# A change to a kernel

A Trainium2 kernel in raw Bass. Each change is traced through the code before it is run; then its result is given, and at the end why.

## The inputs

From the reference program:

~~~python
kernel_name = 'mk_pixart_seq_d2_seqx_r4_19f760'
~~~

The reference program's inputs, by name, type and shape:

~~~text
x: float32 [64, 128, 256]
cond_1024: float32 [64, 256]
ctx_1024: float32 [64, 128, 256]
L0_xcond_w_ada: float32 [256, 2304]
L0_xcond_b_ada: float32 [2304]
L0_xcond_w_qkv: float32 [256, 768]
L0_xcond_b_qkv: float32 [768]
L0_xcond_w_so: float32 [256, 256]
L0_xcond_b_so: float32 [256]
L0_xcond_w_q: float32 [256, 256]
L0_xcond_b_q: float32 [256]
L0_xcond_w_kv: float32 [256, 512]
L0_xcond_b_kv: float32 [512]
L0_xcond_w_co: float32 [256, 256]
L0_xcond_b_co: float32 [256]
L0_xcond_w_m1: float32 [256, 2048]
L0_xcond_b_m1: float32 [2048]
L0_xcond_w_m2: float32 [1024, 256]
L0_xcond_b_m2: float32 [256]
L1_xcond_ln_gamma: float32 [256]
L1_xcond_ln_beta: float32 [256]
L1_xcond_Wq: float32 [256, 256]
L1_xcond_Wk: float32 [256, 256]
L1_xcond_Wv: float32 [256, 256]
L1_xcond_router_W: float32 [768, 3]
L1_xcond_router_b: float32 [3]
L1_xcond_e_w1: float32 [3, 768, 512]
L1_xcond_e_b1: float32 [3, 512]
L1_xcond_e_w2: float32 [3, 512, 256]
L1_xcond_e_b2: float32 [3, 256]
L1_xcond_gate_w1: float32 [768, 256]
L1_xcond_gate_b1: float32 [256]
L1_xcond_gate_w2: float32 [256, 256]
L1_xcond_gate_b2: float32 [256]
L1_xcond_out_w: float32 [256, 256]
L1_xcond_out_b: float32 [256]
~~~

## The kernel

This version passes the check below. Parts that the changes do not touch are left out, as marked.

~~~python
from contextlib import ExitStack
import concourse.bass as bass
from concourse import mybir
import numpy as np
F32 = mybir.dt.float32
BF16 = mybir.dt.bfloat16
ACT = mybir.ActivationFunctionType
ALU = mybir.AluOpType
AX = mybir.AxisListType
P = 128
C = 256
KC = C // P
G = 4
T = G * P
H = 16
D = C // H
HID = 1024
E = 3
RH = 2 * C
EC = E * RH // P
MC = HID // P
# ... lines 22 to 38 stand in the diff
    + [("evidence", i) for i in range(2 * E)] + [("evidence_gate", 0), ("evidence_router", 0)]
    + [("e2_out", i) for i in range(EC // 2)]
)
UNITS = 2 * G
# ... lines 43 to 45 left out
def with_next(steps, at):
    out = list(steps)
    for step, i in zip([("ln", 3), ("turn_next", 0), ("turn_next", 1), ("ctx_next", 0), ("ctx_next", 1)], at):
        out.insert(i, step)
    return out
STAGE_A = (
    [("q", 1), ("k", 1), ("first_scores", 0)]
    + attention_steps(0)
    + [("k", 2), ("project", 1), ("v", 2), ("residual", 1), ("ln", 2), ("turn_x", 2), ("q", 2),
       ("first_scores", UNITS)]
    + with_next(attention_steps(1), (12, 19, 22, 26, 29))
    + [("v_next", 0), ("project", 2), ("v_next", 1), ("residual", 2)]
)
STAGE_B = (
    [("lnb", 3), ("turn_b", 3)]
    + [(s, m) for m in range(MC) for s in ("mlp_a", "mlp_b")]
    + [("mlp_down", i) for i in range(MC)]
    + [("residual_b", 0), ("lnb", 4), ("turn_b", 4), ("query", 0), ("query", 1), ("match", 0), ("normalise", 0)]
# ... lines 64 to 90 left out
def uses(names, banks, fixed=None):
    count, out, i = {b: 0 for b in banks}, {}, 0
    for name in names:
        if fixed and name in fixed:
            b = fixed[name]
        else:
            b = banks[i % len(banks)]
            i += 1
        out[name] = (b, count[b])
        count[b] += 1
    return out
# ... lines 102 to 119 stand in the diff
)
def per_group(use, b):
    return sum(v[0] == b for v in use.values())
# ... lines 123 to 130 left out
def program(nc, t, out):
    B = t["x"].shape[0]
    NG = B // G
    ctx = ExitStack()
    with ctx:
        def sb(name, shape, kind=F32):
            return ctx.enter_context(nc.sbuf_tensor(name, shape, kind))
        ident = sb("ident", [P, P])
        w_qkv = sb("w_qkv", [P, KC, 3 * C])
        w_so = sb("w_so", [P, KC, C])
        w_q = sb("w_q", [P, KC, C])
        w_kv = sb("w_kv", [P, KC, 2 * C])
        w_co = sb("w_co", [P, KC, C])
        w_m1 = sb("w_m1", [P, KC, 2 * HID])
        w_m2 = sb("w_m2", [P, MC, C])
        w_query = sb("w_query", [P, KC, C])
        w_r = sb("w_r", [P, 2 * KC, 32])
        w_e1 = sb("w_e1", [P, 2 * KC, E * RH])
        w_g1 = sb("w_g1", [P, 2 * KC, C])
# ... lines 150 to 163 stand in the diff
        beta = sb("beta", [P, KC])
        head_mask = sb("head_mask", [P, 2])
        b_v = sb("b_v", [P, 2, C])
        b_k = sb("b_k", [P, 2, 2, KC])
        with ExitStack() as early:
            def st(name, shape, kind=F32):
                return early.enter_context(nc.sbuf_tensor(name, shape, kind))
# ... lines 171 to 176 stand in the diff
            e1_anchor = st("e1_anchor", [P, KC, E * RH])
            condT = st("condT", [P, KC, B])
            b_e1 = st("b_e1", [P, EC + 2])
            b_r = st("b_r", [E, 1])
            w_ada = st("w_ada", [P, KC, 9 * C])
# ... lines 182 to 186 left out
            e2 = st("e2", [P, EC, C])
            eb2T = st("eb2T", [P, KC, E])
            out_b3 = st("out_b3", [3 * 32, C])
# ... lines 190 to 196 stand in the diff
            siluT = st("siluT", [P, KC, B])
            b_ada = st("b_ada", [P, 18])
# ... lines 199 to 202 left out
        hB = sb("hB", [P, KC, T])
        z = sb("z", [P, 2, T])
        th = sb("th", [P, 2, T])
        hidden = sb("hidden", [P, EC + 2, T])
        x2 = sb("x2", [P, G, C])
        x1 = sb("x1", [P, G, C])
# ... lines 209 to 211 left out
        ctxT_a = sb("ctxT_a", [P, KC, T])
        hT = sb("hT", [P, KC, T])
# ... lines 214 to 221 stand in the diff
        neg_max = sb("neg_max", [P, 2, 8])
        left = sb("left", [P, 4, P])
# ... lines 224 to 243 left out
        x_in = sb("x_in", [P, G, C])
        ctx_a = sb("ctx_a", [P, G, C])
        xn = sb("xn", [P, G, C])
# ... lines 247 to 251 left out
        bank = [ctx.enter_context(nc.psum_tensor(f"bank{i}", [P, T], F32)) for i in range(4, 8)]
        bank = {i + 4: b for i, b in enumerate(bank)}
        score = ctx.enter_context(nc.psum_tensor("score", [P, 2, 8, P], F32))
        def sem(name):
            return ctx.enter_context(nc.semaphore(name))
# ... lines 257 to 259 left out
        s_fill, s_drain = sem("s_fill"), sem("s_drain")
        s_cond, s_qkv, s_x, s_out = sem("s_cond"), sem("s_qkv"), sem("s_x"), sem("s_out")
        s_const, s_dve, s_act, s_ready = sem("s_const"), sem("s_dve"), sem("s_act"), sem("s_ready")
        names = ("filled4 filled5 filled6 filled7 drained4 drained5 drained6 drained7 "
# ... lines 264 to 270 stand in the diff
        now = [0]
        def use_a(name, i, r=None):
            r = now[0] if r is None else r
            b, n = (A_USE_LAST if r == NG - 1 else A_USE)[name, i]
            return (b, n) if b in (6, 7) else (b, r * A_COUNT[b] + n)
        def use_b(name, i, r=None):
# ... lines 277 to 287 stand in the diff
            return a.rearrange("(m p) -> p m", p=P)
        e_w1 = t["L1_xcond_e_w1"]
# ... lines 290 to 295 left out
        def _(sp):
            sp.dma_start(cond[:, :], t["cond_1024"]).then_inc(s_cond, 16)
            for dst, name in ((Wq, "Wq"), (Wk, "Wk"), (Wv, "Wv")):
                sp.dma_start(dst[:, :, :], rows(t[f"L1_xcond_{name}"])).then_inc(s_qkv, 16)
            for dst, name in ((out_w, "out_w"), (w_g2, "gate_w2")):
                sp.dma_start(dst[:, :, :], rows(t[f"L1_xcond_{name}"])).then_inc(s_fold, 16)
            for e in range(E):
                sp.dma_start(e2[:, 4 * e:4 * e + 4, :], rows(t["L1_xcond_e_w2"][e])).then_inc(s_fold, 16)
            n_small = 0
            for dst, src in [
                (b_ada[:, :], cols(t["L0_xcond_b_ada"])),
                (b_e1[:, 0:EC], t["L1_xcond_e_b1"].rearrange("e (m p) -> p (e m)", p=P)),
# ... lines 308 to 315 stand in the diff
                (eb2T[:, 1, :], t["L1_xcond_e_b2"].rearrange("e (k p) -> p k e", p=P)[:, 1, :]),
# ... lines 317 to 326 stand in the diff
            assert n_small == N_SMALL
            sp.dma_start(w_ada[:, :, :], rows(t["L0_xcond_w_ada"])).then_inc(s_ada, 16)
            sp.dma_start(x_in[:, :, :], x_d[0]).then_inc(s_x, 16)
            for dst, name in ((w_qkv, "w_qkv"), (w_so, "w_so"), (w_q, "w_q"), (w_kv, "w_kv"), (w_co, "w_co")):
                sp.dma_start(dst[:, :, :], rows(t[f"L0_xcond_{name}"])).then_inc(s_main_a, 16)
            sp.dma_start(ctx_a[:, :, :], ctx_d[0]).then_inc(s_group, 16)
            sp.dma_start(g1_raw[:, :, :], g_w1[:, KC:, :]).then_inc(s_anchor, 16)
            sp.dma_start(r_raw[:, :, :], r_w[:, KC:, :]).then_inc(s_anchor, 16)
            for e, src in enumerate(e1_part(2)):
                sp.dma_start(e1_anchor[:, :, e * RH:(e + 1) * RH], src).then_inc(s_anchor, 16)
            for e, src in enumerate(e1_part(1)):
                sp.dma_start(e1_ev[:, :, e * RH:(e + 1) * RH], src).then_inc(s_evidence, 16)
            for dst, name in ((w_m1, "w_m1"), (w_m2, "w_m2")):
                sp.dma_start(dst[:, :, :], rows(t[f"L0_xcond_{name}"])).then_inc(s_main_b, 16)
            for e, src in enumerate(e1_part(0)):
                sp.dma_start(w_e1[:, 0:KC, e * RH:(e + 1) * RH], src).then_inc(s_main_b, 16)
            sp.dma_start(w_g1[:, 0:KC, :], g_w1[:, 0:KC, :]).then_inc(s_main_b, 16)
            sp.dma_start(w_r[:, 0:KC, 0:E], r_w[:, 0:KC, :]).then_inc(s_main_b, 16)
            sp.wait_ge(s_group, 16)
# ... lines 346 to 351 stand in the diff
            def round_(r):
# ... lines 353 to 360 stand in the diff
                    sp.wait_ge(filled[b], n + 1)
                    if with_b:
                        after(use_b("evidence", 1))
                    else:
                        sp.wait_ge(s_drain, len(SETUP) + FOLDS.index(("anchor", 3)) + 1)
                    sp.dma_start(ctx_b[:, :, :], ctx_a[:, :, :]).then_inc(R["moved"], 16)
                    sp.dma_start(ctxT_b[:, :, :], ctxT_a[:, :, :]).then_inc(R["moved"], 16)
                    if r + 1 < NG:
                        sp.wait_ge(R["moved"], 32 * (r + 1))
                        sp.dma_start(ctx_a[:, :, :], ctx_d[r + 1]).then_inc(R["loaded"], 16)
                if with_b:
# ... lines 372 to 377 stand in the diff
        def enter(eng):
            eng.wait_ge(go, 1)
        @block.gpsimd
        def _(pool):
            pool.memset(minus_half[:, :], -0.5).then_inc(s_const, 1)
            pool.memset(ident[:, :], 0.0).then_inc(s_const, 1)
            pool.memset(row_of32[:, :, :], 0.0).then_inc(s_const, 1)
            pool.memset(bias_rows[:, :], 0.0).then_inc(s_const, 1)
            pool.memset(w_r[:, :, :], 0.0).then_inc(s_const, 1)
            pool.memset(router_b[:, :, :], 0.0).then_inc(s_const, 1)
            pool.wait_ge(s_const, 6)
            pool.affine_select(out=ident[:, :], in_=ident[:, :], compare_op=ALU.not_equal, fill=1.0, base=0,
# ... lines 390 to 396 stand in the diff
            def rstd_a(k):
                pool.wait_ge(R["var_ready"], k)
# ... lines 399 to 428 left out
        def _(pe):
            mm = nc.tensor.matmul
            def drained_of(name, k):
                pe.wait_ge(s_drain, SETUP.index((name, k)) + 1)
            def setup_product(name, k, ps):
# ... lines 434 to 458 left out
                elif name == "e_b2":
                    pe.wait_ge(s_small, 16 * N_SMALL)
# ... lines 461 to 469 left out
                                      out_w[:, c, :], start=c == 0, stop=c == KC - 1)
                elif name == "ada":
# ... lines 472 to 481 stand in the diff
                        drained_of("turn_w", 2)
                    kk, e = k // E, k % E
# ... lines 484 to 496 left out
                elif name == "anchor":
                    if k == 0:
                        pe.wait_ge(s_anchor, 16 * N_ANCHOR)
# ... lines 500 to 517 left out
            def fill_a(name):
# ... lines 519 to 524 left out
            def fill_b(name):
                b, n = use_b(*name)
                pe.wait_ge(drained[b], n)
                return bank[b], filled[b]
            def has(use):
                pe.wait_ge(drained[use[0]], use[1] + 1)
            def scores(k):
                b, half, before = k % UNITS // 2, k % 2, 2 * UNITS * now[0]
# ... lines 533 to 552 left out
            def values(n):
                b, at = n % G, 2 * G * now[0] + n
# ... lines 555 to 577 left out
            def project(names, weight, c0, source):
                for m in range(KC):
                    ps, f = fill_a((names, m))
                    for kk in range(KC):
                        last = mm(ps[:, :], weight[:, kk, c0 + m * P:c0 + (m + 1) * P], source[:, kk, :],
                                  start=kk == 0, stop=kk == KC - 1)
                    last.then_inc(f, 1)
# ... lines 585 to 593 left out
            def make_values(name, p, source, w, c0):
                ps, f = fill_a((name, p))
                for b in range(2):
                    for kk in range(KC):
# ... lines 598 to 610 stand in the diff
                    turn("ctx1", ctx_a, fill_a)
                elif name == "ctx_next":
                    pe.wait_ge(R["loaded"], 16 * (now[0] + 1))
# ... lines 614 to 652 left out
                elif name == "last_a":
                    turn_probs(k)
# ... lines 655 to 666 stand in the diff
                    turn(f"x{k}", xnb, fill_b)
                elif name in ("mlp_a", "mlp_b"):
# ... lines 669 to 672 left out
                    c0 = (HID if name == "mlp_b" else 0) + k * P
                    for kk in range(KC):
# ... lines 675 to 695 stand in the diff
                        has(use_b("x4", 0))
                        has(use_b("x4", 1))
# ... lines 698 to 701 left out
                elif name == "match":
                    ps, f = fill_b(("match", 0))
                    pe.wait_ge(R["moved"], 32 * now[0])
# ... lines 705 to 724 left out
                elif name == "router":
                    ps, f = fill_b(("router", 0))
                    for kk in range(2 * KC):
                        if kk >= KC:
                            has(use_b("evidence", kk - KC))
                        source = hB if kk < KC else evT
# ... lines 731 to 738 left out
                elif name in ("expert_x", "expert_v"):
# ... lines 740 to 743 left out
                    source, k0 = (hB, 0) if name == "expert_x" else (evT, KC)
# ... lines 745 to 749 left out
                elif name in ("mix0", "mix1"):
                    half = int(name[-1])
# ... lines 752 to 763 left out
            def round_(r):
                now[0] = r
                if r == 1:
                    pe.wait_ge(s_drain, len(SETUP) + len(FOLDS))
                    pe.wait_ge(s_main_b, 16 * N_MAIN_B)
                for stage, step in steps_of(r, NG - 1):
                    if stage == "fold":
# ... lines 771 to 773 left out
                        else:
                            pe.wait_ge(s_drain, len(SETUP) + n - 1)
# ... lines 776 to 779 left out
            for r in range(NG + 1):
                round_(r)
# ... lines 782 to 791 stand in the diff
                    f_(condT[:, :, :].rearrange("p c b -> p (c b)"), ps[:, 0:KC * B], ACT.Copy)
                    last = f_(siluT[:, :, :].rearrange("p c b -> p (c b)"), ps[:, KC * B:2 * KC * B], ACT.Copy,
                              scale=0.5)
# ... lines 795 to 799 left out
                elif name == "query":
                    last = f_(w_query[:, :, :].rearrange("p c n -> p (c n)"), ps[:, :], ACT.Copy,
                              scale=float(C) ** -0.5)
                elif name == "e_b2":
                    for i in range(3):
                        last = f_(bias_rows[32 * i:32 * i + E, :], ps[32 * i:32 * i + E, 0:C], ACT.Copy)
                elif name == "e2_out":
# ... lines 807 to 813 stand in the diff
                elif name == "evidence_gate":
                    last = f_(w_g1[:, KC:, :].rearrange("p c n -> p (c n)"), ps[:, :], ACT.Copy)
# ... lines 816 to 822 stand in the diff
                last.then_inc(s_drain, 1)
            act.wait_ge(s_cond, 16)
            f_(cond_th[:, :], cond[:, :], ACT.Tanh, scale=0.5).then_inc(s_act, 1)
            for n, step in enumerate(SETUP):
                if step == ("e_b2", 0):
                    act.wait_ge(s_small, 16 * N_SMALL)
                act.wait_ge(s_fill, n + 1)
                setup_drain(*step, bank[4 + n % 4])
            act.drain().then_inc(s_ready, 1)
            def take(use):
                b, n = use
                act.wait_ge(filled[b], n + 1)
                return bank[b], drained[b]
            def modulated(dest, use, scale, shift, group):
                ps, d = take(use)
                for b in range(G):
                    last = f_(dest[:, b * P:(b + 1) * P], ps[:, b * P:(b + 1) * P], ACT.Identity,
                              scale=vectors[:, group, scale, b:b + 1], bias=vectors[:, group, shift, b:b + 1])
                last.then_inc(d, 1)
            def copied(dest, use, **kw):
                ps, d = take(use)
                f_(dest, ps[:, :], ACT.Identity if kw else ACT.Copy, **kw).then_inc(d, 1)
            def exps(k, half):
                act.wait_ge(R["maxed"], 4 * UNITS * now[0] + 2 * k + half + 1)
                for j in range(4 * half, 4 * half + 4):
# ... lines 848 to 851 left out
                    last = f_(prob[:, k % 2, j, :], score[:, k % 2, j, :], ACT.Exp,
                              scale=float(D) ** -0.5, bias=neg_max[:, k % 2, j:j + 1], **kw)
# ... lines 854 to 858 left out
            def copy_turned(k):
                at = 2 * UNITS * now[0] + k
# ... lines 861 to 864 left out
            def step_a(name, k):
# ... lines 866 to 881 left out
                elif name == "k":
                    for c in range(KC):
                        ps, d = take(use_a(f"k{k}", c))
                        for e in range(2):
                            last = f_(kM[:, c, :, e, :], ps[:, :].rearrange("p (b n) -> p b n", b=G), ACT.Identity,
                                      scale=head_mask[:, e:e + 1], bias=b_k[:, k - 1, e, c:c + 1])
# ... lines 888 to 895 left out
                    exps(k, 1)
                elif name == "last_a":
# ... lines 898 to 905 stand in the diff
                        modulated(hB[:, 0, :], use_b("x3", 0), SC3, SH3, now[0] - 1)
                    else:
                        for c in range(KC):
                            copied(hB[:, c, :], use_b("x4", c), scale=gamma[:, c:c + 1], bias=beta[:, c:c + 1])
                elif name == "mlp_a":
                    ps, d = take(use_b("a", k))
# ... lines 912 to 922 stand in the diff
                    ps, d = take(use_b("match", 0))
                    act.wait_ge(R["wmax_ready"], now[0])
# ... lines 925 to 932 left out
                elif name == "router":
                    ps, d = take(use_b("router", 0))
                    for b in range(G):
                        last = f_(logitT[:, b * P:(b + 1) * P], ps[:, b * P:(b + 1) * P], ACT.Identity,
                                  bias=router_b[:, now[0] - 1, b:b + 1])
                    last.then_inc(d, 1)
                elif name == "router_turn":
# ... lines 940 to 945 stand in the diff
                elif name == "mix1":
                    ps, d = take(use_b("mix", 2 * k + 1))
                    if k >= 2:
                        b, n = use_b("mix", 2 * k - 3)
                        act.wait_ge(drained[b], n + 1)
                    f_(gate_th[:, k % 2, :], ps[:, C:2 * C], ACT.Tanh, scale=0.5).then_inc(R["gate_ready"], 1)
            def round_(r):
                now[0] = r
                for stage, step in steps_of(r, NG - 1):
                    if stage == "fold":
                        n = FOLDS.index(step)
                        act.wait_ge(s_fill, len(SETUP) + n + 1)
                        setup_drain(*step, bank[6 + n % 2])
# ... lines 959 to 964 left out
        def _(dve):
            v = nc.vector
            count = [0]
# ... lines 968 to 971 left out
            def after(n):
                dve.wait_ge(R["dve_step"], n)
            def take(use):
                b, n = use
                dve.wait_ge(filled[b], n + 1)
                return bank[b], drained[b]
            def layer_norm(x, xn, k, stats, mean_var, var_eps, rstd, eps, sems):
                ready, rstd_ready, xn_ready = (R[s] for s in sems)
# ... lines 980 to 992 left out
            def modulated(dest, use, scale, shift, group):
                ps, d = take(use)
                for b in range(G):
                    last = v.tensor_scalar(dest[:, b * P:(b + 1) * P], ps[:, b * P:(b + 1) * P],
                                           vectors[:, group, scale, b:b + 1], vectors[:, group, shift, b:b + 1], ALU.mult, ALU.add)
                last.then_inc(d, 1)
# ... lines 999 to 1014 left out
            def top(k, half):
# ... lines 1016 to 1019 left out
                at = heads[0]
# ... lines 1021 to 1034 left out
            def pick(k, half, n):
                dve.wait_ge(R["exped"], 4 * UNITS * now[0] + 2 * k + half + 1)
# ... lines 1037 to 1049 left out
            def output(n):
                b = n % G
                dve.wait_ge(R["inv_copied"], 2 * G * now[0] + n + 1)
# ... lines 1053 to 1065 stand in the diff
                            b, n = use_a("x2", c)
                            dve.wait_ge(filled[b], n + 1)
                    normalise_a(x_mid if k == 2 else x_in, 2 * now[0] + k)
                elif name == "turn_x":
                    if k == 1:
                        modulated(hT[:, 1, :], use_a("x1", 1), SC1 + 1, SH1 + 1, now[0])
                    else:
# ... lines 1073 to 1080 stand in the diff
                elif name == "v_next":
                    keep_values(use_a("v3", k), k, 0)
                elif name in ("unit_a", "unit_b"):
                    half = int(name == "unit_b")
                    first = half == 0 and k % 2 == 0 and k % UNITS > 0
# ... lines 1086 to 1094 left out
                        output(k // 2 - 1)
                elif name == "last_a":
                    invert(k // 2)
# ... lines 1098 to 1112 stand in the diff
                    .then_inc(R["hidden_ready"], 1)
            def step_b(name, k):
# ... lines 1115 to 1123 stand in the diff
                    modulated(hB[:, 1, :], use_b("x3", 1), SC3 + 1, SH3 + 1, now[0] - 1)
                elif name == "mlp_b":
                    b, n = use_b("a", k)
                    dve.wait_ge(drained[b], n + 1)
                    n = step(v.scalar_tensor_tensor(z[:, k % 2, :], th[:, k % 2, :], 1.0, z[:, k % 2, :],
                                                    ALU.add, ALU.mult))
                    ps, d = take(use_b("b", k))
                    after(n)
# ... lines 1132 to 1142 stand in the diff
                                    negate=True).then_inc(R["wmax_ready"], 1)
                elif name == "normalise":
                    b, n = use_b("match", 0)
                    dve.wait_ge(drained[b], n + 1)
                    after(step(v.reciprocal(w_sum[:, :], w_sum[:, :])))
                    v.tensor_tensor(wgt[:, :, :], wgt[:, :, :], w_sum[:, :].unsqueeze(2).to_broadcast([P, G, P]),
                                    ALU.mult).then_inc(R["wgt_ready"], 1)
                elif name == "router_turn":
                    ps, d = take(use_b("router", 1))
                    v.tensor_reduce(logit[:, :, :], ps[:, :].rearrange("p (b k e) -> p b e k", b=G, k=2 * KC)[:, :, 0:E, :],
                                    AX.X, ALU.add).then_inc(d, 1)
                    b, n = use_b("router", 1)
                    dve.wait_ge(drained[b], n + 1)
# ... lines 1156 to 1158 left out
                elif name == "route":
                    dve.wait_ge(R["lexp_ready"], now[0])
                    after(step(v.tensor_reduce(l_sum[:, :], l_exp[:, :, :], AX.X, ALU.add)))
                    after(step(v.reciprocal(l_sum[:, :], l_sum[:, :])))
                    route_step[0] = step(v.scalar_tensor_tensor(
# ... lines 1164 to 1176 stand in the diff
                    silu_done(EC + 1)
                elif name == "mix0":
# ... lines 1179 to 1181 left out
                    v.scalar_tensor_tensor(mix[:, k, :], ps[:, C:2 * C], route[:, k, 1:2], mix[:, k, :],
                                           ALU.mult, ALU.add).then_inc(d, 1)
                elif name == "mix1":
                    ps, d = take(use_b("mix", 2 * k + 1))
                    b, n = use_b("mix", 2 * k)
                    dve.wait_ge(drained[b], n + 1)
                    dve.wait_ge(R["gate_ready"], G * (now[0] - 1) + k + 1)
# ... lines 1189 to 1191 left out
                    v.scalar_tensor_tensor(mix[:, k, :], gate_th[:, k % 2, :], 1.0, mix[:, k, :],
                                           ALU.add, ALU.mult).then_inc(d, 1)
# ... lines 1194 to 1204 left out
            def done(ins):
                ins.then_inc(s_dve, 1)
                setup[0] += 1
            def settle():
                dve.wait_ge(s_dve, setup[0])
# ... lines 1210 to 1218 left out
            dve.wait_ge(s_small, 16 * N_SMALL)
# ... lines 1220 to 1223 left out
            dve.wait_ge(s_fold, 16 * N_FOLD)
            done(v.tensor_scalar(w_g2[:, :, :], w_g2[:, :, :], 0.5, None, ALU.mult))
            dve.wait_ge(s_drain, SETUP.index(("e_b2", 0)) + 1)
# ... lines 1227 to 1231 left out
            for i in range(3):
# ... lines 1233 to 1236 left out
                if i < 2:
                    done(v.tensor_tensor(bias_rest[:, :], rest[:, :], part_of[i][:, :], ALU.subtract))
                    rest = bias_rest
# ... lines 1240 to 1255 stand in the diff
            for r in range(NG + 1):
                round_(r)
# ... lines 1258 to 1278 left out
~~~

## The check

Each version is built for the chip and then run in the instruction-level simulator with its race detector on. The run must end, and the outputs must be finite and agree with the reference within bounds. A version can fail by a data race, a semaphore race, a deadlock, NaN or inf, wrong values, a read of memory that it has not written, or a refusal by the build. The simulator fills memory that was never written with NaN and refuses most reads of bytes that still belong to an earlier tile. The race detector takes semaphore waits and drains, with what follows from them, as order. Queue order serves between TensorE's matmuls and transposes, except in the row-tile case below; on another engine it does not order a compute instruction's write after an earlier compute instruction's read, whatever the distance. It also counts as data races, when nothing orders them, two engines on one PSUM bank and 32-partition quadrant, reads included; two matmuls from different row tiles of one tiling mode into one bank and quadrant; and two Pool instructions in which different Q7 cores both read or both write the same 16 partitions, the cores being counted from each operand's start partition. A wait on an engine's compute instruction covers its earlier compute instructions. Most reads of SBUF or PSUM bytes last written under another tensor's name are refused, padding included.

## Change 1, to the kernel above

~~~diff
--- before.py
+++ after.py
@@ -22,17 +22,18 @@
 TOPK = 16
 GONE = float(np.float32(-3.0e38))
 EPS0, EPS1 = 1e-6, 1e-5
-SH1, SC1, GA1, SH2, SC2, GA2, SH3, SC3, GA3 = range(0, 18, 2)
-GB1, GB2, GB3 = 18, 20, 22
-N_SMALL, N_FOLD, N_EVIDENCE, N_ANCHOR, N_MAIN_A, N_MAIN_B = 21, 5, 3, 5, 5, 7
-EB = 24
-GB = EB + EC
-NV = GB + 2
-N1 = SC1 + 2
-NA = GB2 + 2
+SH1, SC1, SH2, SC2, SH3, SC3 = range(0, 12, 2)
+ADA = [m for m in range(18) if m % 6 < 4]
+GATE_AT = [C * i for i in (2, 5, 8)]
+N_GATES = 3
+N_SMALL, N_FOLD, N_EVIDENCE, N_ANCHOR, N_MAIN_A, N_MAIN_B = 22, 5, 3, 5, 5, 7
+EB = len(ADA)
+NV = EB + EC + 2
+R_GATE, R_SO, R_CO, R_M2 = range(E, E + 4)
+N_ROWS = E + 4
 SETUP = (
     [("cond", 0)] + [("turn_w", i) for i in range(3)] + [("turn_e2", i) for i in range(EC // 2)]
-    + [("query", 0), ("e_b2", 0)] + [("ada", i) for i in range(5)]
+    + [("query", 0), ("e_b2", 0)] + [("ada", i) for i in range(3)] + [("gates", i) for i in range(2)]
 )
 FOLDS = (
     [("anchor", i) for i in range(4)] + [("anchor_router", 0)]
@@ -102,18 +103,18 @@
 def two(*names):
     return [(n, i) for n in names for i in range(2)]
 A_BEFORE = two("q1", "k1")
-A_BETWEEN = two("k2", "y1", "v2", "r1", "x2", "q2")
+A_BETWEEN = two("k2", "y1", "v2", "x2", "q2")
 A_WITHIN = two("x3", "ctx3")
-A_AFTER = [("v3", 0), ("y2", 0), ("y2", 1), ("v3", 1)] + two("r2")
+A_AFTER = [("v3", 0), ("y2", 0), ("y2", 1), ("v3", 1)]
 A_USE = uses(A_BEFORE + A_BETWEEN + A_WITHIN + A_AFTER, (4, 5), {n: 4 for n in A_WITHIN})
-A_USE_LAST = uses(A_BEFORE + A_BETWEEN + two("y2", "r2"), (4, 5))
+A_USE_LAST = uses(A_BEFORE + A_BETWEEN + two("y2"), (4, 5))
 FIRST_67 = 3
 for _n, _name in enumerate(("x1", "ctx1", "v1")):
     A_USE[_name, 0], A_USE[_name, 1] = (6, _n), (7, _n)
 B_USE = uses(
     two("x3")
     + [(n, m) for m in range(MC) for n in ("a", "b")]
-    + two("down", "r3", "x4", "query") + [("match", 0), ("weights", 0)] + two("evidence")
+    + two("down", "x4", "query") + [("match", 0), ("weights", 0)] + two("evidence")
     + [("router", 0), ("router", 1)] + [("expert", j) for j in range(EC + 2)]
     + [("mix", 2 * b + i) for b in range(G) for i in range(2)],
     (6, 7),
@@ -150,14 +151,14 @@
         w_g2 = sb("w_g2", [P, KC, C])
         w_e2 = sb("w_e2", [P, EC, C])
         bias_parts = sb("bias_parts", [P, C], BF16)
-        row_of = sb("row_of", [P, E + 1, P], BF16)
+        row_of = sb("row_of", [P, N_ROWS, P], BF16)
         router_b = sb("router_b", [P, NG, G])
         vectors = sb("vectors", [P, NG, NV, G])
         minus_half = sb("minus_half", [P, G])
         b_qkv = sb("b_qkv", [P, 6])
         b_q = sb("b_q", [P, 2])
         b_kv = sb("b_kv", [P, 4])
-        b_out = sb("b_out", [P, 6])
+        gate_of = sb("gate_of", [P, 2, G, C])
         b_m1 = sb("b_m1", [P, 2 * MC])
         b_m1h = sb("b_m1h", [P, 2 * MC])
         gamma = sb("gamma", [P, KC])
@@ -171,6 +172,8 @@
             e1_ev = st("e1_ev", [P, KC, E * RH])
             g1_raw = st("g1_raw", [P, 2 * KC, C])
             r_raw = st("r_raw", [P, 2 * KC, E])
+            gate_rows = st("gate_rows", [B, N_GATES, C])
+            b_gate = st("b_gate", [B, N_GATES, C])
             out_w = st("out_w", [P, KC, C])
             WvT = st("WvT", [P, KC, C])
             e2T = st("e2T", [P, KC, EC * P])
@@ -190,7 +193,7 @@
             bias_rows = st("bias_rows", [P, C])
             bias_rest = st("bias_rest", [P, C])
             part_of = [st(f"part{i}", [P, C], BF16) for i in range(3)]
-            row_of32 = st("row_of32", [P, E + 1, P])
+            row_of32 = st("row_of32", [P, N_ROWS, P])
             cond = st("cond", [B, C])
             cond_silu = st("cond_silu", [B, C])
             cond_th = st("cond_th", [B, C])
@@ -214,8 +217,6 @@
         qT = sb("qT", [P, KC, T])
         oT = qT
         kM = sb("kM", [P, KC, G, 2, P])
-        yT2 = kM[:, :, 0:2, :, :].rearrange("p c b e n -> p c (b e n)")
-        yT = {1: hT, 2: yT2}
         vM = sb("vM", [P, G, H // 2, 3, D])
         top2 = sb("top2", [P, 4, 8])
         rowmax = sb("rowmax", [P, 8])
@@ -264,7 +265,7 @@
                  "var_ready rstd_ready xn_ready var_ready_b rstd_ready_b xn_ready_b "
                  "scored maxed exped picked turned copied inverted widened valued inv_copied o_ready dve_step act_step "
                  "th_ready hidden_ready wmax_ready wgt_ready centred lexp_ready "
-                 "gate_ready summed x_loaded loaded moved").split()
+                 "gate_ready summed x_loaded loaded moved gates_kept gate_loaded0 gate_loaded1 x1_ready x2_ready").split()
         R = {n: sem(n) for n in names}
         filled = {i: R[f"filled{i}"] for i in (4, 5, 6, 7)}
         drained = {i: R[f"drained{i}"] for i in (4, 5, 6, 7)}
@@ -277,11 +278,15 @@
             r = now[0] if r is None else r
             b, n = B_USE[name, i]
             return b, FIRST_67 + (r - 1) * B_COUNT[b] + n
+        def gate_use(i, r):
+            u = 3 * r + i
+            return u % 2, 16 * (u // 2 + 1)
         def all_o_before(name):
             return 2 * G * now[0] + {True: 0}.get(name in A_BEFORE, G if name in A_BETWEEN else 2 * G)
         x_d = t["x"].rearrange("(n g) l c -> n l g c", g=G)
         ctx_d = t["ctx_1024"].rearrange("(n g) l c -> n l g c", g=G)
         out_d = out.rearrange("(n g) l c -> n g l c", g=G)
+        gates_d = nc.dram_tensor("gates", [B, N_GATES, C], F32).ap()
         def rows(a):
             return a.rearrange("(k p) n -> p k n", p=P)
         def cols(a):
@@ -308,8 +313,9 @@
                 (b_e1[:, EC:EC + 2], cols(t["L1_xcond_gate_b1"])),
                 (b_r[:, :], t["L1_xcond_router_b"].rearrange("(e a) -> e a", a=1)),
                 (b_qkv[:, :], cols(t["L0_xcond_b_qkv"])), (b_q[:, :], cols(t["L0_xcond_b_q"])),
-                (b_kv[:, :], cols(t["L0_xcond_b_kv"])), (b_out[:, 0:2], cols(t["L0_xcond_b_so"])),
-                (b_out[:, 2:4], cols(t["L0_xcond_b_co"])), (b_out[:, 4:6], cols(t["L0_xcond_b_m2"])),
+                (b_kv[:, :], cols(t["L0_xcond_b_kv"])),
+                *((b_gate[:, i, :], t["L0_xcond_b_ada"][at:at + C].rearrange("(a n) -> a n", a=1).to_broadcast([B, C]))
+                  for i, at in enumerate(GATE_AT)),
                 (b_m1[:, :], cols(t["L0_xcond_b_m1"])),
                 (gamma[:, :], cols(t["L1_xcond_ln_gamma"])), (beta[:, :], cols(t["L1_xcond_ln_beta"])),
                 (eb2T[:, 0, :], t["L1_xcond_e_b2"].rearrange("e (k p) -> p k e", p=P)[:, 0, :]),
@@ -317,10 +323,11 @@
                 (out_b3[:, :], t["L1_xcond_out_b"].rearrange("(a n) -> a n", a=1).to_broadcast([3 * 32, C])),
                 (b_v[:, 0, :], t["L0_xcond_b_qkv"][2 * C:3 * C].rearrange("(a n) -> a n", a=1).to_broadcast([P, C])),
                 (b_v[:, 1, :], t["L0_xcond_b_kv"][C:2 * C].rearrange("(a n) -> a n", a=1).to_broadcast([P, C])),
-                *((bias_rows[32 * i + E:32 * i + E + 1, :], t["L1_xcond_gate_b2"].rearrange("(a n) -> a n", a=1))
-                  for i in range(3)),
+                *((bias_rows[row:row + 65:32, :], t[name].rearrange("(a n) -> a n", a=1).to_broadcast([3, C]))
+                  for row, name in ((R_GATE, "L1_xcond_gate_b2"), (R_SO, "L0_xcond_b_so"), (R_CO, "L0_xcond_b_co"),
+                                    (R_M2, "L0_xcond_b_m2"))),
             ]:
-                if n_small == N_SMALL - 3:
+                if n_small == N_SMALL - 4:
                     sp.wait_ge(s_const, 6)
                 sp.dma_start(dst, src, allow_slow_non_contiguous=True).then_inc(s_small, 16)
                 n_small += 1
@@ -346,6 +353,14 @@
             sp.wait_ge(s_main_a, 16 * N_MAIN_A)
             sp.wait_ge(s_ready, 4)
             sp.sem_inc(go)
+            sp.dma_start(gates_d[:, :, :], gate_rows[:, :, :]).then_inc(R["gates_kept"], 16)
+            sp.wait_ge(R["gates_kept"], 16)
+            def load_gate(i, r):
+                u = 3 * r + i
+                sp.dma_start(gate_of[:, u % 2, :, :], gates_d[G * r:G * r + G, i, :].unsqueeze(0).to_broadcast([P, G, C]))\
+                    .then_inc(R[f"gate_loaded{u % 2}"], 16)
+            load_gate(0, 0)
+            load_gate(1, 0)
             def after(use):
                 b, n = use
                 sp.wait_ge(drained[b], n + 1)
@@ -353,8 +368,13 @@
                 now[0] = r
                 with_a, with_b = r < NG, r > 0
                 if with_a:
+                    if with_b:
+                        after(use_b("down", 1))
+                        load_gate(1, r)
+                    after(use_a("y1", 1))
+                    load_gate(2, r)
                     if r + 1 < NG:
-                        after(use_a("r1", 1))
+                        sp.wait_ge(R["x1_ready"], 4 * r + 2)
                         sp.dma_start(x_in[:, :, :], x_d[r + 1]).then_inc(R["x_loaded"], 16)
                     after(use_a("v2", 1))
                     b, n = use_a("k2", 1)
@@ -372,6 +392,9 @@
                     for b in range(G):
                         sp.wait_ge(R["summed"], G * (r - 1) + b + 1)
                         sp.dma_start(out_d[r - 1, b], mix[:, b, :]).then_inc(s_out, 16)
+                if r + 1 < NG:
+                    after(use_a("y2", 1))
+                    load_gate(0, r + 1)
             for r in range(NG + 1):
                 round_(r)
             sp.wait_ge(s_out, NG * (16 * G))
@@ -390,7 +413,7 @@
                                pattern=[[-1, P]], channel_multiplier=1).then_inc(s_const, 1)
             for i in range(3):
                 pool.affine_select(out=row_of32[:, :, :], in_=row_of32[:, :, :], compare_op=ALU.not_equal, fill=1.0,
-                                   base=-32 * i, pattern=[[-1, E + 1], [0, P]], channel_multiplier=1)\
+                                   base=-32 * i, pattern=[[-1, N_ROWS], [0, P]], channel_multiplier=1)\
                     .then_inc(s_const, 1)
                 pool.wait_ge(s_const, 8 + i)
             pool.tensor_copy(row_of[:, :, :], row_of32[:, :, :]).then_inc(s_const, 1)
@@ -472,10 +495,15 @@
                     if k == 0:
                         pe.wait_ge(s_ada, 16)
                         drained_of("cond", 0)
-                    for m in range(4 * k, min(4 * k + 4, 18)):
+                    for j in range(4 * k, 4 * k + 4):
                         for kk in range(KC):
-                            last = mm(ps[:, m % 4 * B:(m % 4 + 1) * B], w_ada[:, kk, m * P:(m + 1) * P],
+                            last = mm(ps[:, j % 4 * B:(j % 4 + 1) * B], w_ada[:, kk, ADA[j] * P:(ADA[j] + 1) * P],
                                       siluT[:, kk, :], start=kk == 0, stop=kk == KC - 1)
+                elif name == "gates":
+                    for i in range(2 * k, min(2 * k + 2, N_GATES)):
+                        for kk in range(KC):
+                            last = mm(ps[0:B, i % 2 * C:(i % 2 + 1) * C], siluT[:, kk, :],
+                                      w_ada[:, kk, GATE_AT[i]:GATE_AT[i] + C], start=kk == 0, stop=kk == KC - 1)
                 elif name == "evidence":
                     if k == 0:
                         pe.wait_ge(s_evidence, 16 * N_EVIDENCE)
@@ -598,13 +626,15 @@
                         last = mm(ps[:, b * C:(b + 1) * C], source[:, kk, (2 * p + b) * P:(2 * p + b + 1) * P],
                                   w[:, kk, c0:c0 + C], start=kk == 0, stop=kk == KC - 1)
                 last.then_inc(f, 1)
-            def turn_back(names, source, fill):
+            def to_tokens(names, k, fill, row, weight, source):
                 for p in range(2):
                     ps, f = fill((names, p))
+                    pe.wait_ge(R["o_ready"], 2 * G * now[0] + (k - 1) * G + 2 * p + 2)
                     for b in range(2):
-                        for c in range(KC):
-                            last = nc.tensor.transpose(ps[:, b * C + c * P:b * C + (c + 1) * P],
-                                                       source[:, c, (2 * p + b) * P:(2 * p + b + 1) * P], ident[:, :])
+                        o, at = ps[:, b * C:(b + 1) * C], (2 * p + b) * P
+                        mm(o, row_of[:, row, :], bias_parts[:, :], start=True, stop=False)
+                        for kk in range(KC):
+                            last = mm(o, source[:, kk, at:at + P], weight[:, kk, :], start=False, stop=kk == KC - 1)
                     last.then_inc(f, 1)
             def step_a(name, k):
                 if name == "turn_ctx":
@@ -655,12 +685,7 @@
                 elif name == "last_b":
                     values(k // 2)
                 elif name == "project":
-                    pe.wait_ge(R["o_ready"], 2 * G * now[0] + k * G)
-                    project(f"y{k}", w_so if k == 1 else w_co, 0, oT)
-                elif name == "residual":
-                    has(use_a(f"y{k}", 0))
-                    has(use_a(f"y{k}", 1))
-                    turn_back(f"r{k}", yT[k], fill_a)
+                    to_tokens(f"y{k}", k, fill_a, *((R_SO, w_so) if k == 1 else (R_CO, w_co)), oT)
             def step_b(name, k):
                 if name == "turn_b":
                     pe.wait_ge(R["xn_ready_b"], 2 * (now[0] - 1) + k - 2)
@@ -675,21 +700,20 @@
                         last = mm(ps[:, :], w_m1[:, kk, c0:c0 + P], hB[:, kk, :], start=kk == 0, stop=kk == KC - 1)
                     last.then_inc(f, 1)
                 elif name == "mlp_down":
-                    m, quarter = k // 4, k % 4
+                    p, quarter = k // 4, k % 4
                     if quarter == 0:
-                        fill_b(("down", m))
-                    b = use_b("down", m)[0]
-                    for kk in (2 * quarter, 2 * quarter + 1):
-                        if m == 0:
-                            has(use_b("b", kk))
-                        last = mm(bank[b][:, :], w_m2[:, kk, m * P:(m + 1) * P], hidden[:, kk, :],
-                                  start=kk == 0, stop=kk == MC - 1)
+                        fill_b(("down", p))
+                    bk = use_b("down", p)[0]
+                    for b in range(2):
+                        o, at = bank[bk][:, b * C:(b + 1) * C], (2 * p + b) * P
+                        if quarter == 0:
+                            mm(o, row_of[:, R_M2, :], bias_parts[:, :], start=True, stop=False)
+                        for kk in (2 * quarter, 2 * quarter + 1):
+                            if p == 0 and b == 0:
+                                has(use_b("b", kk))
+                            last = mm(o, hidden[:, kk, at:at + P], w_m2[:, kk, :], start=False, stop=kk == MC - 1)
                     if quarter == 3:
-                        last.then_inc(filled[b], 1)
-                elif name == "residual_b":
-                    has(use_b("down", 0))
-                    has(use_b("down", 1))
-                    turn_back("r3", hB, fill_b)
+                        last.then_inc(filled[bk], 1)
                 elif name == "query":
                     ps, f = fill_b(("query", k))
                     if k == 0:
@@ -782,10 +806,10 @@
         @block.scalar
         def _(act):
             f_ = nc.scalar.activation
-            def vector_rows(ps, first, k, count, bias):
-                for j in range(4 * k, min(4 * k + 4, count)):
+            def vector_rows(ps, first, k, rows_of, bias):
+                for j, row in list(enumerate(rows_of))[4 * k:4 * k + 4]:
                     last = f_(vectors[:, :, first + j, :], ps[:, j % 4 * B:(j % 4 + 1) * B]
-                              .rearrange("p (n g) -> p n g", g=G), ACT.Identity, bias=bias[:, j:j + 1])
+                              .rearrange("p (n g) -> p n g", g=G), ACT.Identity, bias=bias[:, row:row + 1])
                 return last
             def setup_drain(name, k, ps):
                 if name == "cond":
@@ -807,7 +831,10 @@
                     last = f_(w_e2[:, 2 * k:2 * k + 2, :].rearrange("p c n -> p (c n)"), ps[:, :], ACT.Copy,
                               scale=0.5)
                 elif name == "ada":
-                    last = vector_rows(ps, 0, k, 18, b_ada)
+                    last = vector_rows(ps, 0, k, ADA, b_ada)
+                elif name == "gates":
+                    n = min(2, N_GATES - 2 * k)
+                    last = f_(gate_rows[:, 2 * k:2 * k + n, :].rearrange("p i c -> p (i c)"), ps[0:B, 0:n * C], ACT.Copy)
                 elif name == "evidence":
                     kk, e = k // E, k % E
                     last = f_(w_e1[:, KC + kk, e * RH:(e + 1) * RH], ps[:, :], ACT.Copy)
@@ -816,7 +843,7 @@
                 elif name == "evidence_router":
                     last = f_(w_r[:, KC:, 0:E], ps[:, 0:KC * E].rearrange("p (c e) -> p c e", c=KC), ACT.Copy)
                 elif name == "anchor":
-                    last = vector_rows(ps, EB, k, EC + 2, b_e1)
+                    last = vector_rows(ps, EB, k, range(EC + 2), b_e1)
                 elif name == "anchor_router":
                     last = f_(router_b[0:E, :, :], ps[0:E, 0:B].rearrange("p (n g) -> p n g", g=G), ACT.Identity,
                               bias=b_r[:, 0:1])
@@ -898,8 +925,6 @@
                     copy_turned(k)
                 elif name == "last_b":
                     copy_inverse(k // 2)
-                elif name == "project":
-                    modulated(yT[k][:, 0, :], use_a(f"y{k}", 0), (GA1, GA2)[k - 1], (GB1, GB2)[k - 1], now[0])
             def step_b(name, k):
                 if name == "turn_b":
                     if k == 3:
@@ -912,11 +937,8 @@
                     if k >= 2:
                         use = use_b("b", k - 2)
                         act.wait_ge(drained[use[0]], use[1] + 1)
-                    f_(z[:, k % 2, :], ps[:, :], ACT.Identity, bias=b_m1[:, k:k + 1])
+                    f_(z[:, k % 2, :], ps[:, :], ACT.Identity, scale=0.5, bias=b_m1h[:, k:k + 1])
                     f_(th[:, k % 2, :], ps[:, :], ACT.Tanh, scale=0.5, bias=b_m1h[:, k:k + 1]).then_inc(d, 1)
-                elif name == "mlp_down" and k % 4 == 3:
-                    m = k // 4
-                    modulated(hB[:, m, :], use_b("down", m), GA3 + m, GB3 + m, now[0] - 1)
                 elif name == "query":
                     copied(qs[:, k, :], use_b("query", k))
                 elif name == "match":
@@ -940,6 +962,13 @@
                     act.wait_ge(R["centred"], now[0])
                     f_(l_exp[:, :, :], logit[:, :, :], ACT.Exp).then_inc(R["lexp_ready"], 1)
                 elif name == "expert_v":
+                    ps, d = take(use_b("expert", k))
+                    if k >= 2:
+                        act.wait_ge(R["hidden_ready"], (EC + 2) * (now[0] - 1) + k - 1)
+                    for b in range(G):
+                        last = f_(z[:, k % 2, b * P:(b + 1) * P], ps[:, b * P:(b + 1) * P], ACT.Identity,
+                                  bias=vectors[:, now[0] - 1, EB + k, b:b + 1])
+                    last.then_inc(d, 1)
                     b, n = use_b("expert", k)
                     act.wait_ge(drained[b], n + 1)
                     f_(th[:, k % 2, :], z[:, k % 2, :], ACT.Tanh, scale=0.5).then_inc(R["th_ready"], 1)
@@ -1053,13 +1082,21 @@
                 out_ = oT[:, :, b * P:(b + 1) * P]
                 v.tensor_tensor(out_, bank[5][:, 0:C].rearrange("p (c n) -> p c n", c=KC), out_, ALU.mult)\
                     .then_inc(R["o_ready"], 1)
+            def gated(names, use, i, r, product, source, dest, ready):
+                slot, n = gate_use(i, r)
+                dve.wait_ge(R[f"gate_loaded{slot}"], n)
+                for p in range(2):
+                    pair = [a[:, 2 * p:2 * p + 2, :].rearrange("p b c -> p (b c)")
+                            for a in (gate_of[:, slot, :, :], product, source, dest)]
+                    ps, d = take(use(names, p))
+                    v.tensor_tensor(pair[1], ps[:, :], pair[0], ALU.mult).then_inc(d, 1)
+                    b, n = use(names, p)
+                    dve.wait_ge(drained[b], n + 1)
+                    v.tensor_tensor(pair[3], pair[1], pair[2], ALU.add).then_inc(ready, 1)
             def step_a(name, k):
                 if name == "ln":
                     if k == 2:
-                        b, n = use_a("r1", 1)
-                        dve.wait_ge(drained[b], n + 1)
-                        b, n = use_a("r1", 0)
-                        dve.wait_ge(drained[b], n + 1)
+                        dve.wait_ge(R["x1_ready"], 4 * now[0] + 2)
                     elif k == 3:
                         dve.wait_ge(R["x_loaded"], 16 * (now[0] + 1))
                         for c in range(KC):
@@ -1073,8 +1110,6 @@
                         modulated(hT[:, 1, :], use_a("x2", 1), SC2 + 1, SH2 + 1, now[0])
                 elif (name, k) == ("turn_next", 1):
                     modulated(hT[:, 1, :], use_a("x3", 1), SC1 + 1, SH1 + 1, now[0] + 1)
-                elif name == "project":
-                    modulated(yT[k][:, 1, :], use_a(f"y{k}", 1), (GA1, GA2)[k - 1] + 1, (GB1, GB2)[k - 1] + 1, now[0])
                 elif name == "v":
                     for p in range(2):
                         keep_values(use_a(f"v{k}", p), p, k - 1)
@@ -1098,15 +1133,9 @@
                 elif name == "last_b":
                     output(k // 2)
                 elif name == "residual":
-                    for p in range(2):
-                        ps, d = take(use_a(f"r{k}", p))
-                        source, dest = x_in if k == 1 else x1, x1
-                        if k == 1 and p == 0 and now[0]:
-                            b, n = use_b("r3", 1)
-                            dve.wait_ge(drained[b], n + 1)
-                        v.tensor_tensor(dest[:, 2 * p:2 * p + 2, :].rearrange("p b c -> p (b c)"), ps[:, :],
-                                        source[:, 2 * p:2 * p + 2, :].rearrange("p b c -> p (b c)"), ALU.add)\
-                            .then_inc(d, 1)
+                    if k == 1 and now[0]:
+                        dve.wait_ge(R["x2_ready"], 2 * now[0])
+                    gated(f"y{k}", use_a, k - 1, now[0], x1 if k == 1 else xn, x_in if k == 1 else x1, x1, R["x1_ready"])
             def silu_done(j):
                 dve.wait_ge(R["th_ready"], (EC + 2) * (now[0] - 1) + j + 1)
                 v.scalar_tensor_tensor(hidden[:, j, :], th[:, j % 2, :], 1.0, z[:, j % 2, :], ALU.add, ALU.mult)\
@@ -1115,9 +1144,10 @@
                 if name == "lnb":
                     if k == 3 and now[0] > 1:
                         dve.wait_ge(s_out, 16 * G * (now[0] - 1))
-                    for p in range(2):
-                        b, n = use_a("r2", p, now[0] - 1) if k == 3 else use_b("r3", p)
-                        dve.wait_ge(drained[b], n + 1)
+                    if k == 3:
+                        dve.wait_ge(R["x1_ready"], 4 * now[0])
+                    else:
+                        dve.wait_ge(R["x2_ready"], 2 * now[0])
                     layer_norm(x1 if k == 3 else x2, xnb, 2 * (now[0] - 1) + k - 2, stats_b, mean_var_b, var_eps_b, rstd_b,
                                EPS0 if k == 3 else EPS1, ("var_ready_b", "rstd_ready_b", "xn_ready_b"))
                 elif name == "turn_b" and k == 3:
@@ -1132,11 +1162,7 @@
                     v.scalar_tensor_tensor(hidden[:, k, :], ps[:, :], b_m1[:, MC + k:MC + k + 1], z[:, k % 2, :],
                                            ALU.add, ALU.mult).then_inc(d, 1)
                 elif name == "residual_b":
-                    for p in range(2):
-                        ps, d = take(use_b("r3", p))
-                        v.tensor_tensor(x2[:, 2 * p:2 * p + 2, :].rearrange("p b c -> p (b c)"), ps[:, :],
-                                        x1[:, 2 * p:2 * p + 2, :].rearrange("p b c -> p (b c)"), ALU.add)\
-                            .then_inc(d, 1)
+                    gated("down", use_b, 2, now[0] - 1, x2, x1, x2, R["x2_ready"])
                 elif name == "match":
                     ps, d = take(use_b("match", 0))
                     v.tensor_reduce(w_max[:, :], ps[:, :].rearrange("p (b n) -> p b n", b=G), AX.X, ALU.max,
@@ -1164,13 +1190,6 @@
                         route[:, :, :], l_exp[:, :, :], 0.5, l_sum[:, :].unsqueeze(2).to_broadcast([P, G, E]),
                         ALU.mult, ALU.mult))
                 elif name == "expert_v":
-                    ps, d = take(use_b("expert", k))
-                    if k >= 2:
-                        dve.wait_ge(R["hidden_ready"], (EC + 2) * (now[0] - 1) + k - 1)
-                    v.tensor_tensor(z[:, k % 2, :].rearrange("p (b n) -> p b n", b=G),
-                                    ps[:, :].rearrange("p (b n) -> p b n", b=G),
-                                    vectors[:, now[0] - 1, EB + k, :].unsqueeze(2).to_broadcast([P, G, P]), ALU.add)\
-                        .then_inc(d, 1)
                     if k:
                         silu_done(k - 1)
                 elif name == "expert_end":
@@ -1240,16 +1259,12 @@
                     settle()
             dve.wait_ge(s_x, 16)
             normalise_a(x_in, 1)
-            dve.wait_ge(s_drain, SETUP.index(("ada", 4)) + 1)
+            dve.wait_ge(s_drain, SETUP.index(("ada", 2)) + 1)
             for row in (SC1, SC2, SC3):
                 done(v.tensor_scalar(vectors[:, :, row:row + 2, :], vectors[:, :, row:row + 2, :], 1.0, None,
                                      ALU.add))
-            for i, (gate, gb) in enumerate(((GA1, GB1), (GA2, GB2), (GA3, GB3))):
-                for c in range(KC):
-                    done(v.tensor_scalar(vectors[:, :, gb + c, :], vectors[:, :, gate + c, :],
-                                         b_out[:, 2 * i + c:2 * i + c + 1], None, ALU.mult))
-            settle()
-            done(v.tensor_scalar(vectors[:, :, GA3:GA3 + 2, :], vectors[:, :, GA3:GA3 + 2, :], 0.5, None, ALU.mult))
+            dve.wait_ge(s_drain, SETUP.index(("gates", 1)) + 1)
+            done(v.tensor_tensor(gate_rows[:, :, :], gate_rows[:, :, :], b_gate[:, :, :], ALU.add))
             settle()
             dve.drain().then_inc(s_ready, 1)
             enter(dve)
~~~

### Trace

1. Hunks in order.
 - Constants: gates leave `vectors` (`EB = len(ADA)` = 12). `N_SMALL` goes 21→22, `N_ROWS` = 7. SETUP has 3 `ada` and 2 `gates`.
 - Bank uses: `r1`, `r2`, `r3` are dropped from the A lists and `B_USE`.
 - SBUF: `row_of` is widened, `gate_of` is new, `b_out` and `yT` are gone, `gate_rows` and `b_gate` are added.
 - Semaphores: `gates_kept`, `gate_loaded0/1`, `x1_ready`, `x2_ready`.
 - SP: DRAM scratch `gates`, `load_gate`, small loads into `bias_rows`, a new wait for the x_in reload.
 - Pool: pattern `N_ROWS`.
 - PE: `gates` products, `to_tokens` replaces `project` and `turn_back`, `mlp_down` is token-major.
 - ACT: row lists, `gates` drain, `project` and `mlp_down` drains removed, z scaled by 0.5, expert z taken over.
 - DVE: `gated` drains `y1`, `y2`, `down`; the `project` branch is removed; waits move to `x1_ready` and `x2_ready`; setup arithmetic is changed.

2. Constants. ADA picks m = 0–3, 6–9, 12–15, which is 12 rows in three banks of four. SH1, SC1 = 0, 2 then match m = 0,1 and 2,3. `GATE_AT` = 512, 1280, 2048, which are m = 4, 10, 16, the first of each pair of rows left out. Small loads: three `b_out` loads go, three `b_gate` loads come, and three gate-bias loads become four, so 21 − 3 + 3 − 3 + 4 = 22. The wait before the last four, `n_small == N_SMALL - 4`, falls on the first `bias_rows` load. The counts agree.

3. Bias rows. `bias_rows[row:row + 65:32]` with row 3 names partitions 3, 35, 67; with row 6 it names 6, 38, 70. The ACT `e_b2` drain writes 32i..32i+2, so the two sets are disjoint. `row_of` selects p = 32i + row for seven rows. The stationary `row_of[:, row, :]` is [128,128] and the moving `bias_parts` is [128,256], with `start=True` into a 256-column half. Both halves share a bank. Does the second `start=True` harm the first half? In `to_tokens` half 0 has finished by then, so clearing its bits loses nothing.

4. `mlp_down` keeps both halves open across quarters. At quarter 0, b=0 runs bias (`start=True`) plus kk 0,1. Then b=1 runs `start=True` in the same bank and the same four quadrants. The Trainium skill states that a `first_mm` clears the written bits of the whole 2 KiB bank in the quadrants it writes, and that another group's next matmul without it overwrites its partial sum. At quarter 1, b=0 then runs kk=2 with `start=False` on columns 0–255, whose bits are clear. It overwrites, losing the bias and kk 0,1. Quarters 2 and 3 add to that. So on a chip half 0 of each `down` bank would hold only kk 2..7: finite but wrong values, if execution reaches it. `mlp_down` belongs to stage B, first in round 1.

5. Gate slots. u=0 goes to slot 0 (value 16), u=1 to slot 1 (16), u=2 to slot 0 (32) after `y1,1`, u=3 to slot 1 (32) after `y2,1`, u=4 to slot 0 (48) after `down,1`, u=5 to slot 1 (48) after `y1,1`. Each reload waits on the drain increment carried by the multiply that reads the old slot. One DMA per slot is in flight, so each `gate_loaded` count is unambiguous.

6. Who frees `y1`'s banks? Before, ACT drained `y1,0` and DVE drained `y1,1` at step `("project", 1)`. Both branches are removed. The only drain left is `gated`, called from DVE's `elif name == "residual":`, by `v.tensor_tensor(pair[1], ps[:, :], pair[0], ALU.mult).then_inc(d, 1)`.

7. Bank order in round 0. With more than one group round 0 uses `A_USE`. `A_BEFORE` takes indices 0–3, then k2 0/1 → banks 4/5, y1 0/1 → 4/5, v2 0/1 → 4/5. So `v2,0` is the use of bank 4 directly after `y1,0`, and `v2,1` the use of bank 5 directly after `y1,1`. In numbers, bank 4 holds q1, k1, k2, y1, v2 at n = 0, 1, 2, 3, 4. `A_USE_LAST` has the same prefix.

8. Step order. `STAGE_A` is untouched: `("k", 2), ("project", 1), ("v", 2), ("residual", 1)`. DVE therefore reaches `("v", 2)` first: `keep_values(use_a(f"v{k}", p), p, k - 1)`. Its body is not printed, but it is handed the bank use of v2, and its work is to keep those values, so it has to follow `filled[4]` reaching 5. Only afterwards does DVE reach `residual`.

9. PE side. `to_tokens` fills `y1,0` and `y1,1`; `o_ready` for k=1 needs 2 and then 4, all produced by the earlier attention outputs. Then `make_values` calls `fill_a` for `v2,0`. `fill_a` is not printed; `fill_b` shows the form, `pe.wait_ge(drained[b], n)`, and a bank reused without that wait would be written while `y1` is still to be read. So PE needs `drained[4] >= 4`, and the fourth drain of bank 4 is that of `y1,0`, by DVE in `residual` 1.

10. Could another engine break the ring? ACT no longer touches `y1`. SP waits at `after(use_a("y1", 1))` in round 0, on the same missing drain. Gate (0,0) is already loaded, but that does not help, since DVE has not reached `gated`. The ring is: DVE at `v 2` waits for the fill of `v2,0`, PE waits for the drain of `y1,0`, and that drain stands behind `v 2` on DVE's queue. Could `steps_of`, in the lines left out, move `residual` ahead of `v`? The old bank list had `y1, v2, r1`, which matches the printed order, so nothing printed suggests a swap.

11. The same shape recurs at the tail: `("v_next", 0), ("project", 2), ("v_next", 1), ("residual", 2)`, with banks v3,0→4, y2,0→5, y2,1→4, v3,1→5. `v3,1` needs the drain of `y2,0`, which DVE gives after `v_next 1`. This is a second ring.

12. Remaining places. `x2_ready` before `residual` 1 needs 2r, which `residual_b` of round r provides; the old code needed the same order on DVE through `r3`. ACT's expert z write waits `hidden_ready` k−1, as DVE's did. `xn` as product is written after `x3` was taken. These hold.

13. Ranking. The ring at `v2` arises in round 0 on every schedule, since semaphore waits and one queue order make it. The lost partial sums of step 4 lie in round 1 and are not reached. The forecast is a deadlock with PE, DVE and SP all waiting; the remaining doubt is in the unprinted `fill_a`, `keep_values` and `steps_of`.

Verdict before the run: it deadlocks (chance of passing: 4 in 100).

### Result

The version deadlocked.

~~~text
DeadlockException: Deadlock detected!
simulate(): machine quiescent with 38 timeline(s) still parked — deadlock:
  core 0 I-116: parked on SemWait { wait: SyncWait { sync_type: semaphore, id: 124, ant_name: Some("drained5"), wait_mode: sem_ge_imm, wait_value: Some(4), wait_reg: None }, receive_overhead_ns: 0 }
  core 0 I-15240: parked on SemWait { wait: SyncWait { sync_type: semaphore, id: 119, ant_name: Some("filled4"), wait_mode: sem_ge_imm, wait_value: Some(6), wait_reg: None }, receive_overhead_ns: 8 }
[cut]
~~~

## Trying a fix

Steps 9 and 10 found it: `drained5` at 4 is `after(use_a("y1", 1))`; `filled4` at 6 is ACT's `x2,0`, behind the ring. The cut hides the others. `v2` must precede `y1`, keeping `residual` placed; steps 11 and 4 need mending too.

~~~diff
--- before.py
+++ after.py
@@ -53,8 +53,8 @@
     [("q", 1), ("k", 1), ("first_scores", 0)]
     + attention_steps(0)
-    + [("k", 2), ("project", 1), ("v", 2), ("residual", 1), ("ln", 2), ("turn_x", 2), ("q", 2),
+    + [("k", 2), ("v", 2), ("project", 1), ("residual", 1), ("ln", 2), ("turn_x", 2), ("q", 2),
        ("first_scores", UNITS)]
     + with_next(attention_steps(1), (12, 19, 22, 26, 29))
-    + [("v_next", 0), ("project", 2), ("v_next", 1), ("residual", 2)]
+    + [("v_next", 0), ("project", 2), ("residual", 2), ("v_next", 1)]
 )
 STAGE_B = (
@@ -104,5 +104,5 @@
     return [(n, i) for n in names for i in range(2)]
 A_BEFORE = two("q1", "k1")
-A_BETWEEN = two("k2", "y1", "v2", "x2", "q2")
+A_BETWEEN = two("k2", "v2", "y1", "x2", "q2")
 A_WITHIN = two("x3", "ctx3")
 A_AFTER = [("v3", 0), ("y2", 0), ("y2", 1), ("v3", 1)]
@@ -705,12 +705,12 @@
                         fill_b(("down", p))
                     bk = use_b("down", p)[0]
-                    for b in range(2):
-                        o, at = bank[bk][:, b * C:(b + 1) * C], (2 * p + b) * P
-                        if quarter == 0:
-                            mm(o, row_of[:, R_M2, :], bias_parts[:, :], start=True, stop=False)
-                        for kk in (2 * quarter, 2 * quarter + 1):
-                            if p == 0 and b == 0:
-                                has(use_b("b", kk))
-                            last = mm(o, hidden[:, kk, at:at + P], w_m2[:, kk, :], start=False, stop=kk == MC - 1)
+                    b, k0 = quarter // 2, quarter % 2 * (MC // 2)
+                    o, at = bank[bk][:, b * C:(b + 1) * C], (2 * p + b) * P
+                    if k0 == 0:
+                        mm(o, row_of[:, R_M2, :], bias_parts[:, :], start=True, stop=False)
+                    for kk in range(k0, k0 + MC // 2):
+                        if p == 0 and b == 0:
+                            has(use_b("b", kk))
+                        last = mm(o, hidden[:, kk, at:at + P], w_m2[:, kk, :], start=False, stop=kk == MC - 1)
                     if quarter == 3:
                         last.then_inc(filled[bk], 1)
~~~

DVE now drains `v2` before PE refills its banks with `y1`, and `residual` 1 keeps its place after `residual_b`. At the tail `residual` 2 frees `y2,0` before `v3,1` needs bank 5. Each half of `down` finishes before the next `start=True`. Bank counts stay equal. The main risk is a race or wrong values hidden behind the deadlock, especially in the shifted early memory and the unprinted copy into `bias_parts`. Chance of passing: 68 in 100.

The patched version passed the check.

The run confirms that the patched order ends and that the outputs agree; no hunk was run alone, and nothing was run on a chip. The patch cures the fault. "`v2` must precede `y1`" is too strong: `residual` 1 before `v` 2 breaks the ring too, as the tail hunk does. "ACT's `x2,0`" guesses at a left-out line, and that `residual` 1 falls after `residual_b` rests on the unprinted `steps_of`. Given up: `mlp_down` needs the `b` drains 4 to 7 by its second step, formerly by its third and fourth.

## Why change 1 failed

The deciding rule comes from the code: a bank's refill waits for its previous drain, and that drain must not queue behind the consumer of the refill. Before the change the `project` branches of ACT and DVE gave those drains ahead of `v` 2 and `v_next` 1.

A chip would hang too: these are real semaphore waits, and the Trainium skill ("Debugging Trainium Hangs") lists an unsatisfiable set of waits as a cause of hangs.

The trace in hindsight. The forecast of a deadlock was right. Steps 6 to 9 decided it and hold: the removed drains, the bank order, and DVE reaching `v` 2 before `residual` 1.

Steps 8 to 10 rested on the unprinted `keep_values`, `fill_a` and `steps_of`. The deadlock and the passing reorder support those readings, though the message names no engine and its printed part shows neither wait of the ring. Step 10 is wrong to say that SP waits on the same drain as PE: SP waits for the drain of `y1,1` in bank 5, PE for that of `y1,0` in bank 4, and both stand in `residual` 1.

Step 4's second fault, two open groups in one `down` bank, was not reached. By the PSUM page it would leave kk 2..7 alone in half 0. The patched version removes it: `b, k0 = quarter // 2, quarter % 2 * (MC // 2)` finishes one half before the other starts. Step 11's ring was not reached either; the patched order removes it as well.

To carry over. When a PSUM drain moves to a later step or to another engine's queue, check that no earlier step on its new queue waits, directly or through other engines, for a refill of the same bank. When a matmul loop is re-tiled, check that each group in a shared bank and quadrant finishes before the next `start=True` there.
